# A change to a kernel

A Trainium2 kernel in raw Bass. Each change is traced through the code before it is run; then its result is given, and at the end why.

## The inputs

From the reference program:

~~~python
kernel_name = 'mk_gnn_preln_d4_gnn_r8_c6f7a5'
~~~

The reference program's inputs, by name, type and shape:

~~~text
x: float32 [6250, 96]
src: int32 [200000]
dst: int32 [200000]
edge_attr_32: float32 [200000, 32]
L0_gnn_W_in: float32 [96, 96]
L0_gnn_b_in: float32 [96]
L0_gnn_gcn_W: float32 [3, 96, 96]
L0_gnn_gcn_b: float32 [3, 96]
L0_gnn_W_out: float32 [96, 96]
L0_gnn_b_out: float32 [96]
L1_gnn_W1: float32 [96, 96]
L1_gnn_b1: float32 [96]
L1_gnn_a1: float32 [1]
L1_gnn_W2: float32 [96, 96]
L1_gnn_b2: float32 [96]
L2_gnn_mW1: float32 [128, 96]
L2_gnn_mb1: float32 [96]
L2_gnn_mW2: float32 [96, 96]
L2_gnn_mb2: float32 [96]
L2_gnn_gW1: float32 [128, 96]
L2_gnn_gb1: float32 [96]
L2_gnn_gW2: float32 [96, 1]
L2_gnn_gb2: float32 [1]
L2_gnn_uW1: float32 [192, 96]
L2_gnn_ub1: float32 [96]
L2_gnn_uW2: float32 [96, 96]
L2_gnn_ub2: float32 [96]
L2_gnn_ln_g: float32 [96]
L2_gnn_ln_b: float32 [96]
L3_gnn_qW: float32 [96, 96]
L3_gnn_kW: float32 [96, 96]
L3_gnn_vW: float32 [96, 96]
~~~

## The kernel

This version passes the check below. Parts that the changes do not touch are left out, as marked.

~~~python
from contextlib import ExitStack
import numpy as np
import concourse.bass as bass
from concourse import mybir
F32 = mybir.dt.float32
BF16 = mybir.dt.bfloat16
I32 = mybir.dt.int32
ALU = mybir.AluOpType
ACT = mybir.ActivationFunctionType
AX_X = mybir.AxisListType.X
N = 6250
E = 200000
D = 96
# ... lines 14 to 16 left out
P = 128
TILES = -(-N // P)
# ... lines 19 to 23 left out
CH = 125
STEPS = E // CH
U = 16
# ... lines 27 to 32 stand in the diff
TRASH = P
AROWS = 50 * P
assert AROWS >= N + TRASH
# ... lines 36 to 39 left out
PARTS = 3
HALF = (TILES + 1) // 2
GW = 3 * D
# ... lines 43 to 46 left out
C_ID, C_TRI, C_IOTA = 0, P, 2 * P
C_BEFORE = C_IOTA + GRP * P
C_TRASH = C_BEFORE + P
C_GRP = C_TRASH + 1
# ... lines 51 to 58 stand in the diff
    c[:, C_TRI:C_TRI + P] = np.triu(np.ones((P, P)))
    c[:, C_IOTA:C_IOTA + GRP * P] = np.arange(GRP * P)
# ... lines 61 to 64 left out
def build(nc, x, src, dst, src_rows, dst_rows, edge_t, consts, weights, bias, gcn_b, scalars, gate_w, mg_edge, out):
    def dram(name, shape, dt=F32):
        return nc.dram_tensor(name, shape, dt, kind="Internal").ap()
    table = dram("table", (NPAD, D))
    table_mg = dram("table_mg", (NPAD, 2 * D))
# ... lines 70 to 77 stand in the diff
    def by_chunk(ap):
        return ap.rearrange("(p s) f -> p s f", p=CH)
    def by_tile(ap):
        return ap.rearrange("(t p) f -> p t f", p=P)
    with ExitStack() as ctx:
        def sb(name, shape, dt=F32):
            return ctx.enter_context(nc.sbuf_tensor(name, shape, dt))
        def ps(name, shape, dt=F32):
            return ctx.enter_context(nc.psum_tensor(name, shape, dt))
        def sem(name):
            return ctx.enter_context(nc.semaphore(name))
# ... lines 89 to 91 left out
        V = sb("V", [P, TILES, D])
        AGG = sb("AGG", [P, TILES, AW])
        G = sb("G", [P, 2, U, GW])
        A = sb("A", [P, 2, U, 2 * D])
        R = sb("R", [CH, 2, U, AW])
        M = sb("M", [CH, U, AW])
        EA = sb("EA", [P, 2, EG, CH])
        keep = sb("keep", [CH, STEPS])
        kp = sb("kp", [CH, 2, U])
        si = [sb(f"si{h}", [CH, U], I32) for h in (0, 1)]
        di = [sb(f"di{h}", [CH, U], I32) for h in (0, 1)]
        ai = [sb(f"ai{h}", [CH, U], I32) for h in (0, 1)]
        vi = [sb(f"vi{h}", [CH, U], BF16) for h in (0, 1)]
        cont = sb("cont", [CH, 1])
        heads = sb("heads", [CH, 1], I32)
        flags = sb("flags", [CH, 4])
        flag = sb("flag", [P, 1], I32)
        starts = sb("starts", [P, TILES], I32)
        small = sb("small", [CH, 4, U * HEADS])
        C = sb("C", [P, C_W])
        W = sb("W", [D, len(WEIGHTS), D])
        B = sb("B", [P, len(BIASES) + 3, D])
        gw2 = sb("gw2", [P, D])
        sc = sb("sc", [P, 2])
        BD = sb("BD", [P, EG, 2, D])
        hT = sb("hT", [D, 2, GRP * P])
        deg = sb("deg", [P, TILES])
        dinv = sb("dinv", [P, TILES])
        has_in = sb("has_in", [P, TILES])
        ends = sb("ends", [P, TILES], I32)
        st = sb("st", [P, 6, TILES])
        lastg = sb("lastg", [CH, GROUPS])
        open_c = sb("open_c", [CH, 1])
        nxt = sb("nxt", [CH, 1], I32)
        scratch = AGG[:, :, :].rearrange("p t f -> p (t f)")
        dst_i = scratch[0:CH, 0:STEPS].bitcast(I32)
        dst_hi = scratch[0:CH, STEPS:2 * STEPS]
        dst_lo = scratch[0:CH, 2 * STEPS:3 * STEPS]
        OH = M[:, :, :].rearrange("p u f -> p (u f)")[:, 0:2 * GRP * P].rearrange("p (k n) -> p k n", k=2)
        g_flat = G[:, :, :, :].rearrange("p h u f -> p (h u f)")
        a_flat = A[:, :, :, :].rearrange("p h u f -> p (h u f)")
# ... lines 133 to 148 left out
        zeros_bf = a_flat[:, 0:TILES * P // 2].bitcast(BF16)
# ... lines 150 to 152 left out
        krow = V[:, :, :].rearrange("p t f -> p (t f)")[0:CH, 0:2 * U * CH].bitcast(I32).rearrange(
# ... lines 154 to 156 left out
        fill_zeros = g_flat[0:CH, 2304:2304 + FILL_W]
        gmg = [G[0:CH, h, :, 0:2 * D] for h in (0, 1)]
        p_tr = [ps(f"p_tr{k}", [P, 512]) for k in (0, 1)]
# ... lines 160 to 165 stand in the diff
        flags_ready = sem("flags_ready")
        flags_summed = sem("flags_summed")
        flag_ready = sem("flag_ready")
        cleared = sem("cleared")
        adj_cleared = sem("adj_cleared")
        fill_cleared = sem("fill_cleared")
# ... lines 172 to 189 left out
        hT_ready = sem("hT_ready")
        product = sem("product")
        product_used = sem("product_used")
        table_ready = sem("table_ready")
# ... lines 194 to 200 stand in the diff
        open_ready = sem("open_ready")
        edge_landed = [sem(f"edge_landed{h}") for h in (0, 1)]
        edge_product = sem("edge_product")
        edge_added = sem("edge_added")
        gelu_done = sem("gelu_done")
# ... lines 206 to 213 left out
        fill_landed = [sem(f"fill_landed{h}") for h in (0, 1)]
        heads_landed = sem("heads_landed")
        nodes_spread = sem("nodes_spread")
# ... lines 217 to 222 left out
        scattered = [[sem(f"scattered{n}_{a}") for a in range(ACCS)] for n in range(ATTEND + 1)]
# ... lines 224 to 227 left out
        sp_passed = sem("sp_passed")
        block = ctx.enter_context(nc.Block())
        def wait(eng, s, v):
            if not isinstance(v, int) or v > 0:
                eng.wait_ge(s, v)
        def first(i):
            return isinstance(i, int) and i == 0
# ... lines 235 to 246 left out
        def passed(eng, s):
            eng.sem_inc(s, 1)
# ... lines 249 to 255 left out
        def acc_steps(a):
            return len(range(a, U, ACCS))
# ... lines 258 to 261 left out
        def wait_scattered(eng, n, i, h):
            if not first(i):
                for a in range(ACCS):
                    eng.wait_ge(scattered[n][a], i * (32 * acc_steps(a)) + 16 * acc_steps(a) * (h - 1))
        at_batch = lambda i, h: bass.ds(i * (2 * U) + U * h, U)
# ... lines 267 to 269 left out
        def _(sp):
            def load(to, of, slow=False):
                sp.dma_start(to, of, allow_slow_non_contiguous=slow).then_inc(inputs_landed, 16)
            sp.wait_ge(keys_cleared, 4)
            for rows, to in ((src_c, key_s), (dst_c, key_d)):
                sp.dma_start(to[:, LAGS:LAGS + STEPS], rows).then_inc(keys_landed, 16)
                sp.dma_start(to[1:CH, 0:LAGS], rows[0:CH - 1, STEPS - LAGS:STEPS]).then_inc(keys_landed, 16)
                sp.dma_start(to[0:CH - 1, LAGS + STEPS:wide], rows[1:CH, 0:LAGS]).then_inc(keys_landed, 16)
# ... lines 278 to 292 left out
            def clear_sums():
                for a in range(ACCS):
                    sp.dma_start(acc_d[a].rearrange("(p t) f -> p (t f)", p=P),
                                 g_flat[:, 0:AROWS // P * AW]).then_inc(zeros_landed, 16)
            sp.wait_ge(cleared, 2)
            clear_sums()
            def put_table(k, to, of):
                sp.wait_ge(table_ready, k)
# ... lines 301 to 309 stand in the diff
            def sum_pass():
                def body(i, last=False):
                    for h in (0, 1):
                        sp.wait_ge(rows_landed[h], (i + 1) * (16 * U))
# ... lines 314 to 339 stand in the diff
                    if b == 0:
                        put_entries(0)
                    with sp.Fori(max(b * per, 1), (b + 1) * per) as i:
                        put_entries(i)
                for h in (0, 1):
                    sp.wait_ge(entry_stored[h], 16 * U * ITER)
            def load_blocks(n):
# ... lines 347 to 353 left out
                if n == 0:
                    sp.wait_ge(adj_cleared, 16 * TILES)
                    sp.wait_ge(parts_ready, 1)
                tiles(sp, block_of, n)
            def scatter_pass(n, fast, stored):
                q = place(n, fast)
                key_rows = src_rows if n == ATTEND else dst_rows
                def lists(h, i):
                    load_src(h, i, lists_landed)
                    if not fast:
                        sp.dma_start(di[h][:, :], dst_c[:, at_batch(i, h)]).then_inc(lists_landed[h], 16)
# ... lines 365 to 377 stand in the diff
                if q:
                    sp.wait_ge(zeros_wanted, q)
                    clear_sums()
                lists(0, 0)
                lists(1, 0)
# ... lines 383 to 399 stand in the diff
                for a, to in enumerate((scratch, g_flat, a_flat)):
                    sp.dma_start(to[:, 0:TILES * AW].rearrange("p (t f) -> p t f", t=TILES),
# ... lines 402 to 428 left out
        def _(pool):
            pool.memset(g_flat, 0.0).then_inc(cleared, 1)
            pool.memset(a_flat[:, 0:TILES * P // 2], 0.0).then_inc(cleared, 1)
            def gather(to, of, at, s):
                pool.indirect_dma_start(out=to, out_offset=None, in_=of,
                                        in_offset=bass.IndirectOffsetOnAxis(ap=at, axis=0)).then_inc(s, 16)
            def scatter_some(to, of, at, last, s):
                pool.indirect_dma_start(out=to, out_offset=bass.IndirectOffsetOnAxis(ap=at, axis=0), in_=of,
                                        in_offset=None, bounds_check=last, oob_is_err=False).then_inc(s, 16)
# ... lines 438 to 444 stand in the diff
                            gather(G[0:CH, h, j, 0:2 * D], table_mg, si[h][:, j:j + 1], rows_landed[h])
                pool.wait_ge(table_stored, 16 * 2)
                turns(pool, body)
                for h in (0, 1):
                    pool.wait_ge(sums_stored[h], 16 * ITER)
                for t in range(TILES):
                    gather(AGG[:, t, 0:MW], run_m, ends[:, t:t + 1], ends_landed)
            def store_adjacency():
                pool.wait_ge(adj_cleared, 16 * TILES)
# ... lines 454 to 460 left out
            def scatter_pass(n, fast, stored):
                q = place(n, fast)
                def gathers(h, i):
                    if not first(i):
                        pool.wait_ge(gathered_used[h], i + q * ITER)
                    pool.wait_ge(lists_landed[h], (i + (q * ITER + 1)) * (16 if fast else 32))
                    passed(pool, pool_passed)
                    of = table if n < CONVS else table_mg if n == GATE else table_q
# ... lines 469 to 472 left out
                def scatters(h, i):
                    pool.wait_ge(comb_ready, i * 2 + (1 + h + q * 2 * ITER))
                    passed(pool, pool_passed)
                    for j in range(U):
                        a = j % ACCS
                        before = i * (32 * acc_steps(a)) + 16 * (h * acc_steps(a) + j // ACCS)
                        if not isinstance(before, int) or before > 0:
                            pool.wait_ge(scattered[n][a], before)
                            passed(pool, pool_passed)
                        pool.indirect_dma_start(out=acc_d[a],
                                                out_offset=bass.IndirectOffsetOnAxis(ap=ai[h][:, j:j + 1], axis=0),
                                                in_=R[:, h, j, :], in_offset=None,
                                                compute_op=ALU.add).then_inc(scattered[n][a], 16)
# ... lines 486 to 495 stand in the diff
                scatters(0, 0)
                with pool.Fori(1, ITER) as i:
# ... lines 498 to 501 left out
                scatters(1, ITER - 1)
# ... lines 503 to 514 left out
        def _(pe):
# ... lines 516 to 520 left out
            at = {}
            def degrees():
                counts = p_e[0][:, 0:TILES]
                def count(i, h, first=False, last=False):
                    pe.wait_ge(onehot_ready, i * 2 + (1 + h))
                    for j in range(U):
                        mm = pe.matmul(counts, lo_bits[h][:, j, :], hi_bits[h][:, j, 0:TILES],
                                       start=first and j == 0, stop=last and j == U - 1)
                    mm.then_inc(onehot_used, 1)
                count(0, 0, first=True)
                count(0, 1)
                with pe.Fori(1, ITER - 1) as i:
                    count(i, 0)
                    count(i, 1)
                count(ITER - 1, 0)
                count(ITER - 1, 1, last=True)
                pe.wait_ge(deg_ready, 1)
                pe.matmul(p_mm[0][:, 0:TILES], C[:, C_TRI:C_TRI + P], deg[:, :], start=True, stop=True)
                pe.matmul(p_mm[1][:, 0:TILES], C[:, C_TRI + P - 1:C_TRI + P].to_broadcast((P, P)), deg[:, :],
                          start=True, stop=True).then_inc(cum_ready, 1)
            def dense(h_in, ws):
                at["stage"] += 1
                pe.wait_ge(nodes_ready, at["stage"])
                def turn(g):
                    k = at["turn"] + g
                    wait(pe, hT_ready, k - 1)
                    for t in range(GRP * g, min(GRP * g + GRP, TILES)):
                        o = (t - GRP * g) * P
                        mm = pe.transpose(p_tr[k % 2][0:D, o:o + P], h_in[:, t, 0:D], ident)
                    mm.then_inc(turned, 1)
                turn(0)
                for g in range(GROUPS):
# ... lines 553 to 555 left out
                    pe.wait_ge(hT_ready, k + 1)
                    for w in ws:
                        wait(pe, product_used, at["mm"] - 1)
                        for t in range(GRP * g, min(GRP * g + GRP, TILES)):
                            o = t - GRP * g
                            mm = pe.matmul(p_mm[at["mm"] % 2][:, o * D:(o + 1) * D],
                                           hT[:, k % 2, o * P:(o + 1) * P], W[:, WEIGHTS.index(w), :],
                                           start=True, stop=True)
                        mm.then_inc(product, 1)
                        at["mm"] += 1
                at["turn"] += GROUPS
            def close():
                for g in range(GROUPS):
                    pe.wait_ge(open_ready, g + 1)
                    wait(pe, product_used, at["mm"] - 1)
                    for t in range(GRP * g, min(GRP * g + GRP, TILES)):
                        o = t - GRP * g
                        mm = pe.matmul(p_mm[at["mm"] % 2][:, o * MW:(o + 1) * MW], OH[:, g % 2, o * P:(o + 1) * P],
                                       R[:, 1, U - 1, 0:MW], start=True, stop=True)
                    mm.then_inc(product, 1)
                    at["mm"] += 1
            def adjacency(n):
                pe.wait_ge(parts_ready, n + 1)
                def tile(d, b):
# ... lines 580 to 585 left out
                    for c, (lo, hi) in enumerate(((0, HALF), (HALF, TILES))):
                        pe.wait_ge(block_landed[b][c], landed)
                        for s in range(lo, hi):
                            mm = pe.matmul(p_e[b][:, 0:PARTS * D], blk[b][:, s * P:(s + 1) * P],
                                           parts[:, s, :, :].rearrange("p k f -> p (k f)"),
                                           start=s == 0, stop=s == TILES - 1)
                        mm.then_inc(block_used, 1)
                tiles(pe, tile, n)
            def edge_products(i, h):
                pe.wait_ge(edge_landed[h], i * 16 + 16)
                for g in range(U // EG):
                    wait(pe, edge_added, i * (2 * U // EG) + (h * U // EG + g - 1))
                    for c in (0, 1):
                        mm = pe.matmul(p_e[2 * (g % 2) + c][0:CH, 0:4 * D], EA[:, h, g, :],
                                       BD[:, 2 * c:2 * c + 2, :, :].rearrange("p a b f -> p (a b f)"),
# ... lines 601 to 610 stand in the diff
                def body(i):
                    for h in (0, 1):
                        if n == GATE:
                            edge_products(i, h)
                        pe.wait_ge(msg_ready, i * 2 + (1 + h + base))
                        wait(pe, comb_ready, i * 2 + (h + base))
                        for j in range(U):
                            mm = pe.matmul(p_c[j // 4][0:CH, (j % 4) * P:(j % 4) * P + width(n)], same[h][:, j, :],
                                           M[:, j, 0:width(n)], start=True, stop=True)
                        mm.then_inc(combined, 1)
                turns(pe, body)
            def way(fast):
# ... lines 623 to 643 left out
                dense(AGG, ["L2_gnn_mW2"])
                dense(H, ["uW1_x"])
                dense(V, ["uW1_a"])
                dense(T, ["L2_gnn_uW2"])
                dense(H, ["L3_gnn_qW", "L3_gnn_kW", "L3_gnn_vW"])
                scatter_pass(ATTEND, fast)
# ... lines 650 to 655 stand in the diff
                at["root"] += 1
                act.wait_ge(root_wanted, at["root"])
                act.activation(st[:, 1, :], st[:, 0, :], ACT.Sqrt).then_inc(root_ready, 1)
            def dense(n_w=1):
                for g in range(GROUPS):
                    k = at["turn"]
                    act.wait_ge(turned, k + 1)
                    if g >= 2:
                        act.wait_ge(product, at["mm"] + (g - 1) * n_w)
                    cols = min(GRP, TILES - GRP * g) * P
                    act.activation(hT[:, k % 2, 0:cols], p_tr[k % 2][0:D, 0:cols], ACT.Copy).then_inc(hT_ready, 1)
                    at["turn"] += 1
                at["mm"] += n_w * GROUPS
            def gate(i, h):
                act.wait_ge(logit_ready, i * 2 + (1 + h))
                act.activation(small[:, 1, 0:U], small[:, 0, 0:U], ACT.Sigmoid, bias=sc[0:CH, 1:2]
                               ).then_inc(gate_ready, 1)
# ... lines 673 to 683 stand in the diff
                base = place(n, fast) * 2 * ITER
                def body(i):
                    for h in (0, 1):
                        if n == GATE:
                            act.wait_ge(edge_added, i * (2 * U // EG) + (h + 1) * (U // EG))
                            act.activation(gmg[h], gmg[h], ACT.Gelu).then_inc(gelu_done, 1)
                            gate(i, h)
                        if n == ATTEND:
                            act.wait_ge(score_ready, i * 2 + (1 + h))
                            act.activation(M[:, :, D:AW], small[:, 1, :].rearrange("p (u e) -> p u e", u=U),
                                           ACT.Exp).then_inc(exp_ready, 1)
                        act.wait_ge(combined, i * 2 + (1 + h + base))
                        wait_scattered(act, n, i, h)
                        for k in range(U // 4):
                            cp = act.activation(R[:, h, 4 * k:4 * k + 4, 0:width(n)],
                                                p_c[k][0:CH, :].rearrange("p (u f) -> p u f", u=4)[:, :, 0:width(n)],
                                                ACT.Copy)
                        cp.then_inc(comb_ready, 1)
# ... lines 702 to 713 stand in the diff
                root()
                root()
# ... lines 716 to 736 left out
                act.activation(T[:, :, :], T[:, :, :], ACT.Gelu).then_inc(gelu_nodes, 1)
# ... lines 738 to 744 left out
        def _(dve):
            at = {}
# ... lines 747 to 755 left out
            dve.memset(key_d[:, LAGS:LAGS + STEPS], 0).then_inc(keys_cleared, 1)
            dve.memset(key_d[:, LAGS + STEPS:wide], 1 << 30).then_inc(keys_cleared, 1)
            dve.memset(BD[:, :, :, :], 0.0).then_inc(bd_cleared, 1)
# ... lines 759 to 768 left out
            dve.tensor_tensor(flags[:, 2:3], flags[:, 0:1], flags[:, 1:2], ALU.add).then_inc(flags_ready, 1)
            dve.wait_ge(flags_summed, 1)
            dve.tensor_copy(flag[:, :], p_mm[0][:, 0:1]).then_inc(flag_ready, 1)
# ... lines 772 to 826 left out
            def rsqrt(plus):
                at["root"] += 1
                dve.tensor_scalar(st[:, 0, :], st[:, 0, :], plus, None, ALU.add).then_inc(root_wanted, 1)
                dve.wait_ge(root_ready, at["root"])
                dve.reciprocal(st[:, 2, :], st[:, 1, :])
                dve.drain()
                dve.tensor_tensor(st[:, 1, :], st[:, 2, :], st[:, 2, :], ALU.mult)
                dve.drain()
                dve.tensor_tensor(st[:, 1, :], st[:, 1, :], st[:, 0, :], ALU.mult)
                dve.drain()
                dve.tensor_scalar(st[:, 1, :], st[:, 1, :], -0.5, 1.5, ALU.mult, ALU.add)
# ... lines 838 to 847 stand in the diff
                            dve.wait_ge(onehot_used, i * 2 + (h - 1))
                        dve.tensor_tensor(lo_bits[h][:, :, :],
                                          dst_lo[:, at_batch(i, h)].unsqueeze(2).to_broadcast([CH, U, P]),
                                          C[0:CH, C_IOTA:C_IOTA + P].unsqueeze(1).to_broadcast([CH, U, P]),
                                          ALU.is_equal)
                        dve.tensor_tensor(hi_bits[h][:, :, 0:TILES],
                                          dst_hi[:, at_batch(i, h)].unsqueeze(2).to_broadcast([CH, U, TILES]),
                                          C[0:CH, C_IOTA:C_IOTA + TILES].unsqueeze(1).to_broadcast([CH, U, TILES]),
                                          ALU.is_equal).then_inc(onehot_ready, 1)
                turns(dve, onehots)
                dve.wait_ge(onehot_used, 2 * ITER)
                dve.tensor_copy(deg[:, :], p_e[0][:, 0:TILES]).then_inc(deg_ready, 1)
                dve.drain()
                dve.tensor_copy(st[:, 0, :], deg[:, :])
                dve.tensor_scalar(has_in[:, :], deg[:, :], 0.0, None, ALU.is_gt)
                dve.drain()
                rsqrt(1.0)
                dve.tensor_copy(dinv[:, :], st[:, 2, :])
                dve.wait_ge(cum_ready, 1)
                dve.tensor_copy(st[:, 4, :], p_mm[1][:, 0:TILES])
                dve.memset(st[:, 5, :], 1.0)
                dve.drain()
                dve.tensor_tensor_scan(st[:, 3, :], st[:, 5, :], st[:, 4, :], 0.0, ALU.mult, ALU.add)
                dve.drain()
                dve.tensor_tensor(st[:, 3, :], st[:, 3, :], st[:, 4, :], ALU.subtract)
                dve.drain()
                dve.tensor_tensor(st[:, 3, :], st[:, 3, :], p_mm[0][:, 0:TILES], ALU.add)
                dve.drain()
                dve.tensor_scalar(ends[:, :], st[:, 3, :], -1.0, 0.0, ALU.add, ALU.max)
                dve.tensor_scalar(st[:, 4, :], has_in[:, :], 1.0, -float(1 << 22), ALU.subtract, ALU.mult)
                dve.tensor_tensor(st[:, 3, :], st[:, 3, :], deg[:, :], ALU.subtract)
                dve.drain()
                dve.tensor_tensor(starts[:, :], st[:, 3, :], st[:, 4, :], ALU.add)
                dve.drain()
            def norm(to, of, tmp, finish):
                dve.tensor_reduce(st[:, 3, :], of[:, :, :], AX_X, ALU.add)
                dve.drain()
                dve.tensor_scalar(st[:, 3, :], st[:, 3, :], 1.0 / D, None, ALU.mult)
                dve.drain()
                dve.tensor_tensor(to[:, :, :], of[:, :, :], per_node(st[:, 3, :]), ALU.subtract)
                dve.drain()
                dve.tensor_tensor(tmp[:, :, :], to[:, :, :], to[:, :, :], ALU.mult)
# ... lines 890 to 901 left out
            def dense(tos, ready=False):
                if ready:
                    dve.sem_inc(nodes_ready, 1)
                for g in range(GROUPS):
                    for to in tos:
                        dve.wait_ge(product, at["mm"] + 1)
                        n_t = min(GRP, TILES - GRP * g)
                        dve.tensor_copy(to[:, GRP * g:GRP * g + n_t, 0:D],
                                        p_mm[at["mm"] % 2][:, 0:n_t * D].rearrange("p (t f) -> p t f", t=n_t)
                                        ).then_inc(product_used, 1)
                        at["mm"] += 1
                dve.drain()
            def add_feature(ap, name):
# ... lines 915 to 921 stand in the diff
                    dve.drain()
                    if k < PARTS - 1:
# ... lines 924 to 926 left out
                dve.sem_inc(parts_ready, 1)
                def tile(d, b):
                    dve.wait_ge(block_used, d * 2 + (n * TILES * 2 + 2))
                    dve.tensor_reduce(AGG[:, bass.ds(d, 1), 0:D].rearrange("p o f -> p (o f)"),
                                      p_e[b][:, 0:PARTS * D].rearrange("p (k f) -> p f k", k=PARTS), AX_X,
# ... lines 932 to 938 stand in the diff
                        rows = G[0:CH, h, EG * g + 2 * c:EG * g + 2 * c + 2, 0:2 * D]
                        add = dve.tensor_tensor(
# ... lines 941 to 947 stand in the diff
                dve.tensor_reduce(small[:, 0, 0:U], M[:, :, 0:D], AX_X, ALU.add).then_inc(logit_ready, 1)
                dve.wait_ge(gate_ready, i * 2 + (1 + h))
                dve.tensor_tensor(M[:, :, 0:D], hid[:, :, 0:D],
                                  small[:, 1, 0:U].unsqueeze(2).to_broadcast([CH, U, D]), ALU.mult)
                return dve.tensor_copy(M[:, :, D:MW], small[:, 1, 0:U].unsqueeze(2))
            def sum_pass():
# ... lines 954 to 961 stand in the diff
                            if j == 0:
                                wait(dve, sums_stored[h], i * 16)
                            op = dve.scalar_tensor_tensor(out=R[:, h, j, 0:MW], in0=before, scalar=kp[:, h, j:j + 1],
                                                          in1=M[:, j, 0:MW], op0=ALU.mult, op1=ALU.add)
                        op.then_inc(sums_ready[h], 1)
                turns(dve, body)
                def open_nodes(g):
                    if g >= 2:
                        dve.wait_ge(product, at["mm"] - 1)
                    dve.tensor_scalar(OH[:, g % 2, :], C[0:CH, C_IOTA:C_IOTA + GRP * P], lastg[:, g:g + 1],
                                      open_c[:, 0:1], ALU.is_equal, ALU.mult).then_inc(open_ready, 1)
# ... lines 973 to 978 left out
                for g in range(GROUPS):
                    if g + 1 < GROUPS:
                        open_nodes(g + 1)
                    dve.wait_ge(product, at["mm"] + 1)
                    n_t = min(GRP, TILES - GRP * g)
                    to = AGG[:, GRP * g:GRP * g + n_t, 0:MW]
                    dve.tensor_tensor(to, to, p_mm[at["mm"] % 2][:, 0:n_t * MW].rearrange("p (t f) -> p t f", t=n_t),
                                      ALU.add).then_inc(product_used, 1)
                    at["mm"] += 1
                dve.drain()
            def leaders(n, fast, i, h):
                q = place(n, fast)
                key = si[h] if n == ATTEND else di[h]
                dve.wait_ge(lists_landed[h], (i + (q * ITER + 1)) * (16 if fast else 32))
                dve.wait_ge(krow_landed[h], i * 16 + (q * ITER * 16 + 16))
                if not first(i):
                    dve.wait_ge(comb_ready, i * 2 + (h - 1 + q * 2 * ITER))
# ... lines 996 to 1003 left out
                dve.tensor_scalar(small[:, 3, 0:U], key[:, :], C[0:CH, C_TRASH:C_TRASH + 1], -1.0, ALU.subtract,
                                  ALU.mult)
                dve.drain()
                dve.tensor_tensor(small[:, 2, 0:U], small[:, 2, 0:U], small[:, 3, 0:U], ALU.mult)
                dve.drain()
# ... lines 1009 to 1015 stand in the diff
                        dve.drain()
                        dve.scalar_tensor_tensor(out=row, in0=G[0:CH, h, j - 1, D:3 * D] if j else carry,
                                                 scalar=kp[:, h, j:j + 1], in1=row, op0=ALU.mult, op1=ALU.add)
                    dve.drain()
                    dve.tensor_copy(carry, G[0:CH, h, U - 1, D:3 * D])
                q, k, v = (G[0:CH, h, :, c * D:(c + 1) * D] for c in range(3))
# ... lines 1022 to 1032 left out
            def scatter_pass(n, fast):
                q = place(n, fast)
                if fast:
                    dve.wait_ge(nodes_spread, 16 * 2 * TILES)
# ... lines 1037 to 1040 left out
                def body(i):
                    for h in (0, 1):
                        leaders(n, fast, i, h)
                        dve.wait_ge(gathered[n][h], (i + 1) * (16 * U * (2 if n == ATTEND and not fast else 1)))
                        wait(dve, combined, i * 2 + (h + q * 2 * ITER))
# ... lines 1046 to 1052 stand in the diff
                        dve.sem_inc(msg_ready, 1)
                        dve.sem_inc(gathered_used[h], 1)
                turns(dve, body)
                dve.wait_ge(acc_landed, 16 * ACCS * (q + 1))
                for part in (g_flat, a_flat):
                    dve.tensor_tensor(scratch, scratch, part[:, 0:TILES * AW], ALU.add)
# ... lines 1059 to 1061 left out
            def way(fast):
                at.update(mm=0, root=0, table=0)
                def convolution(n, bias_name):
# ... lines 1065 to 1074 left out
                    dve.tensor_tensor(agg, agg, per_node(dinv[:, :]), ALU.mult)
# ... lines 1076 to 1078 left out
                def add_to_x(of):
                    dve.tensor_tensor(X[:, :, :], X[:, :, :], of, ALU.add)
# ... lines 1081 to 1087 stand in the diff
                dve.drain()
                dve.tensor_scalar(H[:, :, :], T[:, :, :], 0.0, None, ALU.max).then_inc(nodes_ready, 1)
                if not fast:
                    dve.memset(R[:, :, :, :], 0.0)
                for n in range(3):
                    convolution(n, str(n))
                    dve.scalar_tensor_tensor(out=H[:, :, :], in0=agg, scalar=0.0, in1=H[:, :, :], op0=ALU.max,
                                             op1=ALU.add).then_inc(nodes_ready, 1)
# ... lines 1096 to 1103 left out
                dve.scalar_tensor_tensor(out=H[:, :, :], in0=agg, scalar=0.0, in1=T[:, :, :], op0=ALU.max,
                                         op1=ALU.add).then_inc(nodes_ready, 1)
# ... lines 1106 to 1113 left out
                add_feature(V[:, :, :], "L2_gnn_gb1").then_inc(table_ready, 1)
# ... lines 1115 to 1144 left out
                dve.sem_inc(table_ready, 1)
# ... lines 1146 to 1156 left out
                dve.tensor_tensor(X[:, :, :], X[:, :, :], agg, ALU.add).then_inc(out_ready, 1)
# ... lines 1158 to 1190 left out
~~~

## The check

Each version is built for the chip and then run in the instruction-level simulator with its race detector on. The run must end, and the outputs must be finite and agree with the reference within bounds. A version can fail by a data race, a semaphore race, a deadlock, NaN or inf, wrong values, a read of memory that it has not written, or a refusal by the build. The simulator fills memory that was never written with NaN and refuses most reads of bytes that still belong to an earlier tile. The race detector takes semaphore waits and drains, with what follows from them, as order. Queue order serves between TensorE's matmuls and transposes, except in the row-tile case below; on another engine it does not order a compute instruction's write after an earlier compute instruction's read, whatever the distance. It also counts as data races, when nothing orders them, two engines on one PSUM bank and 32-partition quadrant, reads included; two matmuls from different row tiles of one tiling mode into one bank and quadrant; and two Pool instructions in which different Q7 cores both read or both write the same 16 partitions, the cores being counted from each operand's start partition. A wait on an engine's compute instruction covers its earlier compute instructions. Most reads of SBUF or PSUM bytes last written under another tensor's name are refused, padding included.

## Change 1, to the kernel above

~~~diff
--- before.py
+++ after.py
@@ -27,6 +27,8 @@
 ITER = STEPS // (2 * U)
 assert CH * STEPS == E and ITER * 2 * U == STEPS
 EG = 4
+BANKS = 8
+assert U == 2 * BANKS
 MW = D + 1
 AW = D + HEADS
 ACCS = 3
@@ -51,8 +53,7 @@
 C_W = C_GRP + GROUPS
 CONVS = 5
 GATE, ATTEND = CONVS, CONVS + 1
-FILL_DMAS = 25
-FILL_W = STEPS // FILL_DMAS * D
+FILL_W = STEPS // ITER * 2 * D
 def shape_constants():
     c = np.zeros((P, C_W), np.float32)
     c[:, C_ID:C_ID + P] = np.eye(P)
@@ -70,8 +71,7 @@
     table_q = dram("table_q", (NPAD, D))
     table_kv = dram("table_kv", (NPAD, 2 * D))
     run_m = dram("run_m", (E, MW))
-    fill_k = dram("fill_k", (E, D))
-    fill_v = dram("fill_v", (E, D))
+    fill_kv = dram("fill_kv", (E, 2 * D))
     adj = dram("adj", (TILES << DHI, 1), BF16)
     adj_v = adj.rearrange("(d p s n) o -> d p (s n o)", d=TILES, p=P, n=P)
     acc_d = [dram(f"acc{a}", (AROWS, AW)) for a in range(ACCS)]
@@ -160,6 +160,7 @@
         p_mm = [ps(f"p_mm{k}", [P, 512]) for k in (0, 1)]
         p_c = [*p_tr, *p_mm]
         p_e = [ps(f"p_e{k}", [P, 512]) for k in range(4)]
+        p_h = [*p_e, *p_tr, *p_mm]
         inputs_landed = sem("inputs_landed")
         keys_cleared = sem("keys_cleared")
         keys_landed = sem("keys_landed")
@@ -194,7 +195,7 @@
         table_stored = sem("table_stored")
         idx_landed = [sem(f"idx_landed{h}") for h in (0, 1)]
         rows_landed = [sem(f"rows_landed{h}") for h in (0, 1)]
-        rows_used = [sem(f"rows_used{h}") for h in (0, 1)]
+        hidden_ready = sem("hidden_ready")
         sums_ready = [sem(f"sums_ready{h}") for h in (0, 1)]
         sums_stored = [sem(f"sums_stored{h}") for h in (0, 1)]
         ends_landed = sem("ends_landed")
@@ -301,9 +302,12 @@
                 sp.dma_start(by_tile(to), of).then_inc(table_stored, 16)
             def load_src(h, i, s):
                 sp.dma_start(si[h][:, :], src_c[:, at_batch(i, h)]).then_inc(s[h], 16)
-            def load_edges(h, i):
+            def load_edges(h, i, fast):
                 if not first(i):
-                    sp.wait_ge(edge_added, i * 8 + (4 * h - 4))
+                    if fast:
+                        sp.wait_ge(edge_product, i * 2 + (h - 1))
+                    else:
+                        sp.wait_ge(edge_added, i * 8 + (4 * h - 4))
                 passed(sp, sp_passed)
                 sp.dma_start(EA[:, h, :, :], edge_t[:, bass.ds(i * (2 * U // EG) + (U // EG) * h, U // EG), :]
                              ).then_inc(edge_landed[h], 16)
@@ -314,26 +318,26 @@
                         passed(sp, sp_passed)
                         if not last:
                             load_src(h, i + 1, idx_landed)
-                            load_edges(h, i + 1)
+                            load_edges(h, i + 1, True)
                         sp.wait_ge(sums_ready[h], i + 1)
                         passed(sp, sp_passed)
                         sp.dma_start(by_chunk(run_m)[:, at_batch(i, h), :], R[:, h, :, 0:MW]
                                      ).then_inc(sums_stored[h], 16)
                 for h in (0, 1):
                     load_src(h, 0, idx_landed)
-                    load_edges(h, 0)
+                    load_edges(h, 0, True)
                 with sp.Fori(0, ITER - 1) as i:
                     body(i)
                 body(ITER - 1, last=True)
             def store_adjacency():
-                for d in range(TILES):
-                    sp.dma_start(adj_v[d, :, 0:TILES * P], zeros_bf).then_inc(adj_cleared, 16)
+                fill_columns = by_chunk(fill_kv).rearrange("p s f -> p (s f)")
                 def put_entries(i):
                     for h in (0, 1):
                         wait(sp, entry_stored[h], i * (16 * U))
                         passed(sp, sp_passed)
                         sp.dma_start(ai[h][:, :], entry[:, at_batch(i, h)]).then_inc(entry_landed[h], 16)
                         sp.dma_start(vi[h][:, :], count_v[:, at_batch(i, h)]).then_inc(entry_landed[h], 16)
+                    sp.dma_start(fill_columns[:, bass.ds(i * FILL_W, FILL_W)], fill_zeros).then_inc(fill_cleared, 16)
                 per = LCOLS // (2 * U)
                 for b in range(STEPS // LCOLS):
                     sp.wait_ge(entries_ready, b + 1)
@@ -365,13 +369,12 @@
                     sp.dma_start(krow[:, h, :, :], key_rows[at_batch(i, h), :].unsqueeze(0).to_broadcast((CH, U, CH))
                                  ).then_inc(krow_landed[h], 16)
                     if n == GATE:
-                        load_edges(h, i)
+                        load_edges(h, i, False)
                 def fill(h, i):
                     wait(sp, gathered_used[h], i)
                     passed(sp, sp_passed)
-                    for c, of in enumerate((fill_k, fill_v)):
-                        sp.dma_start(G[0:CH, h, :, (1 + c) * D:(2 + c) * D], by_chunk(of)[:, at_batch(i, h), :]
-                                     ).then_inc(fill_landed[h], 16)
+                    sp.dma_start(G[0:CH, h, :, D:3 * D], by_chunk(fill_kv)[:, at_batch(i, h), :]
+                                 ).then_inc(fill_landed[h], 16)
                 sp.wait_ge(table_stored, 16 * stored)
                 if fast:
                     sp.wait_ge(nodes_spread, 16 * 2 * TILES)
@@ -383,17 +386,21 @@
                 if fast:
                     fill(0, 0)
                     fill(1, 0)
-                with sp.Fori(0, ITER - 1) as i:
+                def body(i):
                     for h in (0, 1):
                         sp.wait_ge(gathered[n][h], (i + 1) * (16 * U * (2 if n == ATTEND and not fast else 1)))
                         passed(sp, sp_passed)
                         sp.wait_ge(targets_ready, i * 2 + (1 + h + q * 2 * ITER))
                         passed(sp, sp_passed)
+                        for a in range(ACCS):
+                            wait(sp, scattered[n][a], i * (32 * acc_steps(a)) + 16 * acc_steps(a) * h)
+                        passed(sp, sp_passed)
                         lists(h, i + 1)
                         if fast:
-                            if h:
-                                fill(0, i + 1)
-                                fill(1, i + 1)
+                            fill(h, i + 1)
+                body(0)
+                with sp.Fori(1, ITER - 1) as i:
+                    body(i)
                 for a in range(ACCS):
                     sp.wait_ge(scattered[n][a], 16 * acc_steps(a) * 2 * ITER)
                 sp.wait_ge(comb_ready, 2 * ITER * (q + 1))
@@ -438,7 +445,8 @@
             def sum_pass():
                 def body(i):
                     for h in (0, 1):
-                        wait(pool, rows_used[h], i)
+                        if not first(i):
+                            pool.wait_ge(hidden_ready, i * (2 * BANKS) + (BANKS * (h - 1)))
                         pool.wait_ge(idx_landed[h], i * 16 + 16)
                         passed(pool, pool_passed)
                         for j in range(U):
@@ -486,10 +494,10 @@
                 pool.wait_ge(table_stored, 16 * stored)
                 pool.wait_ge(zeros_landed, 16 * ACCS * (q + 1))
                 if fast:
-                    pool.wait_ge(fill_cleared, 16 * 2 * FILL_DMAS)
+                    pool.wait_ge(fill_cleared, 16 * ITER)
                     for t in range(TILES):
-                        scatter_some(fill_k, V[:, t, :], starts[:, t:t + 1], E - 1, nodes_spread)
-                        scatter_some(fill_v, AGG[:, t, 0:D], starts[:, t:t + 1], E - 1, nodes_spread)
+                        scatter_some(fill_kv[:, 0:D], V[:, t, :], starts[:, t:t + 1], E - 1, nodes_spread)
+                        scatter_some(fill_kv[:, D:2 * D], AGG[:, t, 0:D], starts[:, t:t + 1], E - 1, nodes_spread)
                     gather(carry, table_kv, heads[:, 0:1], heads_landed)
                 gathers(0, 0)
                 gathers(1, 0)
@@ -601,10 +609,24 @@
                                        start=True, stop=True)
                     mm.then_inc(edge_product, 1)
             def sum_pass():
+                pe.wait_ge(hT_ready, at["turn"])
+                pe.wait_ge(product_used, at["mm"])
                 def body(i):
                     for h in (0, 1):
-                        edge_products(i, h)
+                        pe.wait_ge(edge_landed[h], i * 16 + 16)
+                        for k in range(BANKS):
+                            wait(pe, gelu_done, i * (2 * BANKS) + (BANKS * (h - 1) + k + 1))
+                            mm = pe.matmul(p_h[k][0:CH, 0:4 * D], EA[:, h, k // 2, :],
+                                           BD[:, 2 * (k % 2):2 * (k % 2) + 2, :, :].rearrange("p a b f -> p (a b f)"),
+                                           start=True, stop=False)
+                        mm.then_inc(edge_product, 1)
+                        pe.wait_ge(rows_landed[h], (i + 1) * (16 * U))
+                        for k in range(BANKS):
+                            pe.matmul(p_h[k][0:CH, 0:4 * D].rearrange("p (a f) -> p a f", a=2), C[0:CH, C_ID:C_ID + CH],
+                                      G[0:CH, h, 2 * k:2 * k + 2, 0:2 * D], start=False, stop=True
+                                      ).then_inc(hidden_ready, 1)
                 turns(pe, body)
+                pe.wait_ge(gelu_done, 2 * BANKS * ITER)
                 close()
             def scatter_pass(n, fast):
                 base = place(n, fast) * 2 * ITER
@@ -650,6 +672,9 @@
             both_ways(pe, way)
         @block.scalar
         def _(act):
+            act.wait_ge(cleared, 2)
+            for d in range(TILES):
+                act.dma_start(adj_v[d, :, 0:TILES * P], zeros_bf).then_inc(adj_cleared, 16)
             act.wait_ge(inputs_landed, 16 * n_inputs)
             at = {}
             def root():
@@ -673,11 +698,12 @@
             def sum_pass():
                 def body(i):
                     for h in (0, 1):
-                        act.wait_ge(edge_added, i * (2 * U // EG) + (h + 1) * (U // EG))
                         wait(act, sums_ready[h], i)
-                        act.activation(A[0:CH, h, :, :], gmg[h], ACT.Gelu).then_inc(gelu_done, 1)
-                        act.wait_ge(gelu_done, i * 2 + (1 + h))
-                        act.sem_inc(rows_used[h], 1)
+                        for k in range(BANKS):
+                            act.wait_ge(hidden_ready, i * (2 * BANKS) + (BANKS * h + k + 1))
+                            act.activation(A[0:CH, h, 2 * k:2 * k + 2, :],
+                                           p_h[k][0:CH, 0:4 * D].rearrange("p (a f) -> p a f", a=2), ACT.Gelu
+                                           ).then_inc(gelu_done, 1)
                         gate(i, h)
                 turns(act, body)
             def scatter_pass(n, fast):
@@ -702,12 +728,6 @@
                 turns(act, body)
             def way(fast):
                 at.update(turn=0, mm=0, root=0)
-                if fast:
-                    act.wait_ge(cleared, 2)
-                    for of in (fill_k, fill_v):
-                        flat = by_chunk(of).rearrange("p s f -> p (s f)")
-                        for k in range(FILL_DMAS):
-                            act.dma_start(flat[:, k * FILL_W:(k + 1) * FILL_W], fill_zeros).then_inc(fill_cleared, 16)
                 def convolution(n):
                     if not fast:
                         scatter_pass(n, fast)
@@ -838,10 +858,9 @@
                 dve.drain()
                 dve.tensor_tensor(st[:, 2, :], st[:, 2, :], st[:, 1, :], ALU.mult)
                 dve.drain()
-            def degrees(fast):
+            def degrees():
                 dve.wait_ge(zeros_landed, 16 * ACCS)
-                if fast:
-                    dve.wait_ge(adj_cleared, 16 * TILES)
+                dve.wait_ge(adj_cleared, 16 * TILES)
                 def onehots(i):
                     for h in (0, 1):
                         if not first(i):
@@ -915,7 +934,7 @@
                 return dve.tensor_tensor(ap, ap, per_feature(name), ALU.add)
             def adjacency(n):
                 if n == 0:
-                    dve.wait_ge(fill_cleared, 16 * 2 * FILL_DMAS)
+                    dve.wait_ge(fill_cleared, 16 * ITER)
                 rest = T[:, :, :]
                 for k in range(PARTS):
                     dve.tensor_copy(parts[:, :, k, :], rest)
@@ -932,7 +951,7 @@
                                       ALU.add).then_inc(adj_used, 1)
                 tiles(dve, tile, n)
                 dve.drain()
-            def hidden(i, h, hid):
+            def add_edges(i, h):
                 for g in range(U // EG):
                     dve.wait_ge(edge_product, i * (2 * U // EG) + (h * U // EG + g + 1))
                     for c in (0, 1):
@@ -941,7 +960,7 @@
                             rows, rows, p_e[2 * (g % 2) + c][0:CH, 0:4 * D].rearrange("p (a f) -> p a f", a=2),
                             ALU.add)
                     add.then_inc(edge_added, 1)
-                dve.wait_ge(gelu_done, i * 2 + (1 + h))
+            def gated(i, h, hid):
                 dve.tensor_tensor(M[:, :, 0:D], hid[:, :, D:2 * D],
                                   gw2[0:CH, :].unsqueeze(1).to_broadcast([CH, U, D]), ALU.mult)
                 dve.drain()
@@ -954,8 +973,8 @@
                 def body(i):
                     for h in (0, 1):
                         dve.tensor_copy(kp[:, h, :], keep[:, at_batch(i, h)])
-                        dve.wait_ge(rows_landed[h], (i + 1) * (16 * U))
-                        hidden(i, h, A[0:CH, h, :, :])
+                        dve.wait_ge(gelu_done, i * (2 * BANKS) + (BANKS * (h + 1)))
+                        gated(i, h, A[0:CH, h, :, :])
                         for j in range(U):
                             before = R[:, h, j - 1, 0:MW] if j else R[:, 1 - h, U - 1, 0:MW]
                             dve.drain()
@@ -1009,7 +1028,7 @@
                 dve.tensor_tensor(ai[h][:, :], small[:, 2, 0:U], key[:, :], ALU.add).then_inc(targets_ready, 1)
             def attend(i, h, fast):
                 if fast:
-                    dve.wait_ge(fill_landed[h], i * 32 + 32)
+                    dve.wait_ge(fill_landed[h], i * 16 + 16)
                     dve.tensor_copy(kp[:, h, :], keep[:, at_batch(i, h)])
                     for j in range(U):
                         row = G[0:CH, h, j, D:3 * D]
@@ -1046,7 +1065,9 @@
                         if n < CONVS:
                             op = dve.tensor_copy(M[:, :, 0:D], G[0:CH, h, :, 0:D])
                         elif n == GATE:
-                            op = hidden(i, h, gmg[h])
+                            add_edges(i, h)
+                            dve.wait_ge(gelu_done, i * 2 + (1 + h))
+                            op = gated(i, h, gmg[h])
                         else:
                             op = attend(i, h, fast)
                         dve.drain()
@@ -1081,7 +1102,7 @@
                     dve.drain()
                 if fast:
                     find_repeats()
-                degrees(fast)
+                degrees()
                 norm(H, X, V, lambda: relu_nodes(H))
                 dense([T])
                 add_feature(T[:, :, :], "L0_gnn_b_in")
~~~

### Trace

1. Hunks, in order:
   - BANKS=8 and an assert on U.
   - FILL_W from ITER.
   - `fill_kv` (E,192) replaces `fill_k` and `fill_v`.
   - `p_h` lists all eight banks.
   - `hidden_ready` replaces `rows_used`.
   - `load_edges` gets `fast`.
   - SP: adjacency zeroing leaves, fills enter `put_entries`, one fill DMA per half, new `scattered` waits, body(0) peeled.
   - Pool: a new gather wait, scatters into column halves of `fill_kv`.
   - PE: `sum_pass` accumulates edges and rows in PSUM.
   - ACT: zeroes adj, and Gelu reads PSUM.
   - DVE: `degrees` always waits `adj_cleared`, `hidden` is split into `add_edges` and `gated`, and `sum_pass` loses its adds.

2. Numbers. STEPS=200000/125=1600, ITER=1600/32=50, U=16=2*8. FILL_W=32*192=6144, where before it was 64*96=6144. `fill_zeros` covers 2304..8448 of G's 9216 columns. A partition of `fill_columns` has 1600*192=307200=50*6144 elements, so trips 0..49 cover it exactly. `fill_cleared` ends at 16*50=800, the new wait value on DVE and Pool. Only the total is waited for, so fills in flight together cannot mislead a waiter.

3. Can the fill source be overwritten before it is read? The guard was and is `fill_cleared` before DVE writes `parts`, and it now waits for all 50. Trip i waits on `entries_ready` and `entry_stored`, which come before adjacency(0), so no cycle shows.

4. adj zeroing on ACT. `act.wait_ge(cleared, 2)` follows both Pool memsets, and 49 DMAs raise `adj_cleared` to 784. Pool, SP and now DVE in both ways wait `16 * TILES`. The slow way reuses A only after the wait that `degrees` holds. An ACT-issued DMA is HWDGE, which is legal.

5. PE `sum_pass`, bank map. Bank k takes EA group k//2 and BD half k%2, giving steps 4(k//2)+2(k%2)=2k and 2k+1, which match G[2k:2k+2]. The width is 384 fp32, under 512. The first matmul has start=True and the second start=False, in one bank each with the same 125 output partitions. By the Trainium skill's PSUM page, a matmul without the first flag adds where the bits are set, so the sum is right. The contractions are 128 and 125 partitions, both from partition 0. The identity is 125x125.

6. PE waits. Before bank k at (i,h), the wait is gelu_done>=16i+8(h-1)+k+1. (0,0): at most 0, skipped. (0,1), k=0: 1. (25,0), k=7: 400, all Gelus through (24,1). (49,1), k=7: 792, all through (49,0). Earlier users of the banks are covered by `hT_ready` at at["turn"] for p_tr and `product_used` at at["mm"] for p_mm. DVE's adjacency reads of p_e precede later `product_used` increments. After the loop, 800 closes the banks before `close()` writes p_mm.

7. G reuse. Pool at (i,h) waits hidden_ready>=16i+8(h-1); use (i-1,h) ended at 16(i-1)+8(h+1), which is the same number. (0,0) and (0,1) are first fills. (49,1) waits 784=16*48+16. Closed.
   EA reuse: `edge_product` i*2+h-1 equals (i-1)*2+h+1. Closed too.

8. A reuse. ACT waits sums_ready[h]>=i, so DVE's `gated` (i-1,h) has finished reading A[h]. DVE waits gelu_done 16i+8(h+1), all eight banks of (i,h). No cycle: ACT's Gelus at (i,1) need DVE only through (i-1,1), or gate(i,0).

9. Now M in DVE's `sum_pass`, one buffer shared by both halves. In the trip (i,0) the j loop issues `dve.drain()` and then `scalar_tensor_tensor(... in1=M[:, j, 0:MW])`. The drain stands before each j, so nothing follows j=15 except `op.then_inc(sums_ready[h], 1)`. The next DVE instructions are the kp copy for h=1, `dve.wait_ge(gelu_done, ...)` and then, in `gated`, `dve.tensor_tensor(M[:, :, 0:D], ...)`. Is the j=15 read of M[:,15] ordered before that write?

10. In the old code, DVE's edge adds for (i,1) came after the j=15 read. ACT waited `edge_added`, and DVE waited ACT's `gelu_done`. A wait on an engine's compute instruction covers its earlier compute instructions, so that round trip ordered the read. The adds have been removed from `sum_pass`.

11. The new chain for (0,1): DVE waits gelu_done>=16. ACT's Gelu at (0,1) waits sums_ready[1]>=0, which is skipped, and hidden_ready 9..16. PE needs gelu_done 1..8, edge_landed[1] and rows_landed[1]. Pool needs idx_landed[1]=16, loaded at the start. ACT's gate(0,0) waits logit_ready 1, which precedes the j loop. None needs sums_ready[0]=1.
    Middle trip (25,1): ACT waits sums_ready[1]>=25, which is (24,1). idx_landed[1] for 25 came from SP body(24), which waited sums_ready[0]>=25, i.e. (24,0). Nothing reaches (25,0).
    For (i+1,0) after (i,1), sums_ready[0]>=i+1 covers (i,0) only, and the index and edge loads for h=0 precede SP's wait on (i,1).
    `sums_stored[h]` is waited for only at j=0, after the M write.

12. Does something else on DVE order it? The first drain inside `gated` follows the M write, and the kp copy is no drain. All lines between the j=15 read and the write are printed. By the check, DVE queue order does not put a write after an earlier read. The Trainium skill's VectorE page likewise says its pipeline flush is no data-visibility fence. M[:,15,0:96] is therefore read and overwritten with nothing between.

13. Rest, briefly.
    - kp[:,h] is rewritten two halves later, with drains between.
    - SP's new `scattered` waits ask for 32i*s+16*s*h, scatters before (i,h), which need no list that SP has yet to load.
    - `fill(h, i+1)` waits gathered_used[h]>=i+1, from DVE at (i,h).
    - `fill_landed` drops to 16 per trip, matching one DMA.
    - Scatters into `fill_kv[:, D:2 * D]` use an offset DRAM view. The Trainium skill does not say how the row step is formed, so a small refusal or value risk remains.

14. Weighing. Matmul, bank and semaphore counts hold. The unordered overwrite of M slot 15 occurs at every half after the first, on every schedule of the fast way. The offset scatter view is only possible trouble. The forecast is a data race on M inside DVE's `sum_pass`.

Verdict before the run: it fails with a data race (chance of passing: 27 in 100).

### Result

The version was refused by the build.

~~~text
AssertionError: indirect_dma_start: the indexed AP [[192, 200000], [1, 96]] (in_ when in_offset is given, out when out_offset is given) must be contiguous. The chip reads each indexed row at base + index * (product of the sizes after the offset axis) and ignores the AP's strides. Index a contiguous view instead, for example flatten the tensor and multiply the indices by the real row stride.
  line 253, in both_ways: way(True)
  line 515, in way: scatter_pass(ATTEND, fast, 5)
  line 499, in scatter_pass: scatter_some(fill_kv[:, 0:D], V[:, t, :], starts[:, t:t + 1], E - 1, nodes_spread)
  line 443, in scatter_some: pool.indirect_dma_start(out=to, out_offset=bass.IndirectOffsetOnAxis(ap=at, axis=0), in_=of,
~~~

## Trying a fix

The build refuses `scatter_some(fill_kv[:, 0:D], V[:, t, :], ...)`. That AP is [[192, 200000], [1, 96]], while the indexed row is placed at base + index * 96. Start s would land at element 96s, not 192s. The change set this off by merging the two tables; the line for `fill_kv[:, D:2 * D]` has the same slip, and step 13 left it only as a risk. The repair needs a contiguous view of 400000 rows of 96, with indices 2s and 2s+1 and bound 2 * E - 1. After `sum_pass`, `ends` has served its gathers and can hold 2s+1, so no SBUF is added. The message does not reach a second fault, found in steps 9 to 12: slot 15 of M is overwritten without order. One drain before `gated` cures it.

~~~diff
--- before.py
+++ after.py
@@ -496,7 +496,8 @@
                 if fast:
                     pool.wait_ge(fill_cleared, 16 * ITER)
+                    fill_rows = fill_kv.rearrange("e (c f) -> (e c) f", c=2)
                     for t in range(TILES):
-                        scatter_some(fill_kv[:, 0:D], V[:, t, :], starts[:, t:t + 1], E - 1, nodes_spread)
-                        scatter_some(fill_kv[:, D:2 * D], AGG[:, t, 0:D], starts[:, t:t + 1], E - 1, nodes_spread)
+                        scatter_some(fill_rows, V[:, t, :], starts[:, t:t + 1], 2 * E - 1, nodes_spread)
+                        scatter_some(fill_rows, AGG[:, t, 0:D], ends[:, t:t + 1], 2 * E - 1, nodes_spread)
                     gather(carry, table_kv, heads[:, 0:1], heads_landed)
                 gathers(0, 0)
@@ -975,4 +976,5 @@
                         dve.tensor_copy(kp[:, h, :], keep[:, at_batch(i, h)])
                         dve.wait_ge(gelu_done, i * (2 * BANKS) + (BANKS * (h + 1)))
+                        dve.drain()
                         gated(i, h, A[0:CH, h, :, :])
                         for j in range(U):
@@ -1005,4 +1007,9 @@
                                       ALU.add).then_inc(product_used, 1)
                     at["mm"] += 1
+                dve.drain()
+                dve.wait_ge(ends_landed, 16 * TILES)
+                dve.tensor_scalar(ends[:, :], starts[:, :], 2.0, 1.0, ALU.mult, ALU.add)
+                dve.drain()
+                dve.tensor_scalar(starts[:, :], starts[:, :], 2.0, None, ALU.mult)
                 dve.drain()
             def leaders(n, fast, i, h):
~~~

The view is contiguous, and nodes without edges keep an index of at least 2^23, past the bound and below 2^24, so the arithmetic is exact. `ends` is rewritten only after 16 * TILES has landed, and the later `table_ready` increment orders both index tiles before Pool. The drain orders M's slot 15. The remaining risks are a left-out later use of `starts` or `ends`, and some fault that the refusal hid. A pass is more likely than not. Chance of passing: 72 in 100.

The patched version passed the check.

The run confirms that the contiguous view with doubled indices builds and gives right values in the simulator; the patched version was not run on a chip. The patch cures the refusal and keeps the merged table. The drain before `gated` was not tested alone, so the race on M is not proven. That `starts` and `ends` have no later use was assumed over left-out lines.

## Why change 1 failed

The rule that decides the case is the builder's, known here from its message: an indexed AP is addressed by the sizes after the offset axis and not by its strides, so it has to be contiguous. Before the change the scatters went to the whole tables `fill_k` and `fill_v`, whose row step equalled their row length.

For M the check's rule is that DVE queue order does not put a write after an earlier read. The removed edge adds had supplied that order.

On a chip. The build refuses this version, so no program exists and nothing reaches a chip.

The trace in hindsight. Step 13 reached the line but closed it as "a small refusal or value risk", and step 14 ranked it "only possible" and forecast a data race, where the build refused the version. Step 13 left open whether the indexed row step follows the view's stride. Working out the address of index 1 in the column view, and comparing the view with the whole tables scattered to before, would have shown that the row stride, 192, and the row length, 96, differ only after the change. Which of them the indexed row step follows is known here from the message. A build refusal also comes before any race.

The race on `M[:,15]` in steps 9 to 12 is a separate claim. The refused version never reached the race detector, so no report confirms it. The printed lines do support it. The patched version has a `dve.drain()` before `gated`, and its pass does not show whether the detector would have objected without it.

To carry over. The AP that an indirect DMA indexes, `in_` for a gather and `out` for a scatter, must be contiguous. Compare its stride along the offset axis with the product of the sizes after that axis; if they differ, as in a column slice of merged tables, the builder refuses it.
